# A change to a kernel

A Trainium2 kernel in Tile. Each change is traced through the code before it is run; then its result is given, and at the end why.

## The inputs

From the reference program:

~~~python
kernel_name = 'mk_recurrent_d1_jaxref_r8_b58ba0'
_drawn_inputs = setup_inputs
def setup_inputs(seed: int=0):
    np.random.seed(seed)
    _w = jnp.asarray
    def _L0_attn_setup():
        import jax, jax.numpy as jnp
        import numpy as np
        EMBED_DIM = 256
        NUM_HEADS = 32
        HEAD_DIM = EMBED_DIM // NUM_HEADS
        BATCH = 2
        SEQ_LEN = 256
        key = jax.random.key(seed)
        ks = jax.random.split(key, 5)
        scale = 1.0 / np.sqrt(EMBED_DIM)
        x = jax.random.normal(ks[0], (BATCH, SEQ_LEN, EMBED_DIM), dtype=jnp.float32)
        Wq = jax.random.normal(ks[1], (EMBED_DIM, EMBED_DIM), dtype=jnp.float32) * scale
        Wk = jax.random.normal(ks[2], (EMBED_DIM, EMBED_DIM), dtype=jnp.float32) * scale
        Wv = jax.random.normal(ks[3], (EMBED_DIM, EMBED_DIM), dtype=jnp.float32) * scale
        Wo = jax.random.normal(ks[4], (EMBED_DIM, EMBED_DIM), dtype=jnp.float32) * scale
        return {'x': x, 'Wq': Wq, 'Wk': Wk, 'Wv': Wv, 'Wo': Wo}
    _L0_attn_in = _L0_attn_setup()
    def _L0_ffn_setup():
        import jax, jax.numpy as jnp
        import numpy as np
        N_GROUP = 8
        TOPK_GROUP = 3
        TOP_K = 6
        ROUTED_SCALE = 1.0
        key = jax.random.key(seed)
        ks = jax.random.split(key, 8)
        B, S, H, I, E = (2, 256, 256, 128, 32)
        SI = 2 * I
        s = 0.02
        return {'hidden_states': jax.random.normal(ks[0], (B, S, H), jnp.float32), 'gate_weight': jax.random.normal(ks[1], (E, H), jnp.float32) * s, 'w1': jax.random.normal(ks[2], (E, I, H), jnp.float32) * s, 'w2': jax.random.normal(ks[3], (E, H, I), jnp.float32) * s, 'w3': jax.random.normal(ks[4], (E, I, H), jnp.float32) * s, 'sw1': jax.random.normal(ks[5], (SI, H), jnp.float32) * s, 'sw2': jax.random.normal(ks[6], (H, SI), jnp.float32) * s, 'sw3': jax.random.normal(ks[7], (SI, H), jnp.float32) * s}
    _L0_ffn_in = _L0_ffn_setup()
    _d = {'L0_attn_x': _L0_attn_in['x'], 'L0_attn_Wq': _L0_attn_in['Wq'], 'L0_attn_Wk': _L0_attn_in['Wk'], 'L0_attn_Wv': _L0_attn_in['Wv'], 'L0_attn_Wo': _L0_attn_in['Wo'], 'L0_ffn_gate_weight': _L0_ffn_in['gate_weight'], 'L0_ffn_w1': _L0_ffn_in['w1'], 'L0_ffn_w2': _L0_ffn_in['w2'], 'L0_ffn_w3': _L0_ffn_in['w3'], 'L0_ffn_sw1': _L0_ffn_in['sw1'], 'L0_ffn_sw2': _L0_ffn_in['sw2'], 'L0_ffn_sw3': _L0_ffn_in['sw3']}
    _x0 = _d['L0_attn_x']
    _d['L0_attn_x'] = jax.random.normal(jax.random.fold_in(jax.random.key(seed), 1), (8, 512, 256), dtype=_x0.dtype)
    del _x0
    return _d
def setup_inputs(seed=0):
    import zlib
    import numpy as np
    out = dict(_drawn_inputs(seed))
    spreads = {}
    factors = {'L0_attn_Wq': 7.196,
     'L0_attn_Wk': 7.267,
     'L0_attn_Wv': 7.167,
     'L0_attn_Wo': 7.189,
     'L0_ffn_gate_weight': 8.0,
     'L0_ffn_w1': 8.0,
     'L0_ffn_w2': 8.0,
     'L0_ffn_w3': 8.0,
     'L0_ffn_sw1': 7.606,
     'L0_ffn_sw2': 7.551,
     'L0_ffn_sw3': 7.53}
    for name, (base, spread) in spreads.items():
        noise = np.random.default_rng([zlib.crc32(name.encode()), seed]).standard_normal(out[name].shape)
        drawn = base * np.exp(spread * noise) if base else spread * noise
        out[name] = jnp.asarray(drawn.astype(out[name].dtype))
    for name, factor in factors.items():
        out[name] = (out[name] * factor).astype(out[name].dtype)
    return out
~~~

## The kernel

This version passes the check below.

~~~python
import math
from contextlib import ExitStack
import concourse.bass as bass
import concourse.tile as tile
from concourse import mybir
from concourse._compat import with_exitstack
from concourse.bass import ds
from concourse.masks import make_identity
F32 = mybir.dt.float32
F16 = mybir.dt.float16
I32 = mybir.dt.int32
AF = mybir.ActivationFunctionType
ALU = mybir.AluOpType
AX = mybir.AxisListType
PSUM = bass.MemoryType.PSUM
MARKS = {}
PROXY = lambda e: e
def mark(i, label):
    MARKS[i.ins.name] = label
    return i
DRAM = bass.MemoryType.DRAM
P = 128
H = 256
T = 4096
NE = 32
NG = 8
K = 6
GT = 4
NGRP = T // (P * GT)
BLOCKS = [1, 2, 2, 2, 1]
CAPS = [128, 256, 256, 256, 128]
LOW = [64, 128, 128, 128, 64]
BUF = [0, 1, 2, 1, 0]
BIG = 262144.0
NEG = -1.0e30
LOWEST = -3.0e38
MARK = 3.0e38
WS = 16.0
IWS = 1.0 / 16.0
HS = 1.0 / 256.0
GS = 0.25
SM = 16.0 / math.sqrt(8.0)
TRIPLE = ((0, 0), (0, 1), (1, 0))
@with_exitstack
def moe_attention_kernel(ctx: ExitStack, tc: tile.TileContext, x, gate, wall, sw13, sw2, aw, out):
    nc = tc.nc
    V, A, G, PE, SP = map(PROXY, (nc.vector, nc.scalar, nc.gpsimd, nc.tensor, nc.sync))
    NB = len(BLOCKS)
    first = [sum(BLOCKS[:b]) for b in range(NB)]
    const = ctx.enter_context(tc.tile_pool(name="const", bufs=1))
    dram = ctx.enter_context(tc.tile_pool(name="dram", bufs=1, space=DRAM))
    def ct(shape, dtype, name):
        return const.tile(shape, dtype, tag=name, name=name)
    ident = ct([P, P], F16, "ident")
    tri = ct([P, P], F16, "tri")
    ones = ct([P, P], F16, "ones")
    mhalf = ct([P, GT], F32, "mhalf")
    base = ct([P, NB, NE], F16, "base")
    flag = ct([P, NB], F32, "flag")
    gw = ct([P, 2, 2, NE], F16, "gw")
    Wh = [ct([P, 2, 768], F16, f"W{e}") for e in range(NE)]
    SW = ct([P, 2, 1024], F16, "SW")
    SW2 = ct([P, 2, 512], F16, "SW2")
    xnT = [ct([P, 4, 512], F16, f"xnT{g}") for g in range(NGRP)]
    M = [ct([P, 2, 2, H], F16, f"M{g}") for g in range(NGRP)]
    wk = ct([P, NGRP, GT, K], F32, "wk")
    gidx = ct([P, NGRP, GT, K], I32, "gidx")
    gdat = ct([P, GT, 16], F32, "gdat")
    edat = ct([P, GT, 34], F32, "edat")
    xs = [dram.tile([NE * CAPS[b], 512], F16, name=f"xs{b}") for b in range(max(BUF) + 1)]
    xs = [xs[i] for i in BUF]
    ys = [dram.tile([NE * CAPS[b], H], F32, name=f"ys{b}") for b in range(NB)]
    comb = dram.tile([NGRP, P, GT, NE], F32, name="comb")
    psA = ctx.enter_context(tc.tile_pool(name="psA", bufs=2, space=PSUM))
    psY = ctx.enter_context(tc.tile_pool(name="psY", bufs=2, space=PSUM))
    psB = ctx.enter_context(tc.tile_pool(name="psB", bufs=4, space=PSUM))
    def bg(shape, dtype, name):
        return psB.tile(shape, dtype, tag="bg", name=name)
    main = ExitStack()
    moe = main.enter_context(tc.tile_pool(name="moe", bufs=2))
    early = ExitStack()
    ep = early.enter_context(tc.tile_pool(name="early", bufs=2))
    rp = early.enter_context(tc.tile_pool(name="route", bufs=1))
    make_identity(nc, ident)
    V.memset(ones, 1.0)
    V.memset(tri, 1.0)
    G.affine_select(out=tri, in_=tri, compare_op=ALU.is_gt, fill=0.0, base=0, pattern=[[1, P]], channel_multiplier=-1)
    V.memset(mhalf, -0.5)
    V.memset(flag, 0.0)
    V.memset(gdat, LOWEST)
    V.memset(edat, LOWEST)
    bi = rp.tile([P, NE], I32, name="bi")
    G.iota(bi, pattern=[[1, NE]], base=0, channel_multiplier=0)
    for b in range(NB):
        V.tensor_scalar(base[:, b, :], bi, CAPS[b] / P, None, ALU.mult)
    zero = Wh[NE - 1][:, 1, :512]
    V.memset(zero, 0.0)
    def split(hi, lo, src, scale):
        A.activation(hi, src, AF.Copy, scale=scale)
        V.scalar_tensor_tensor(lo, src, scale, hi, ALU.mult, ALU.subtract)
    def zero_rows(b, eng, after=None):
        n = CAPS[b] - LOW[b]
        v = xs[b].rearrange("(e r) f -> r e f", e=NE)
        with ExitStack() as st:
            if after is not None:
                st.enter_context(tc.issue_after(after.ins))
            for q in range(NE // 4):
                mark(eng.dma_start(v[LOW[b] :, q * 4 : q * 4 + 4, :], zero[:n].unsqueeze(1).to_broadcast([n, 4, 512])), f"Z{b}")
    def load_small():
        g32 = ep.tile([P, 2, NE], F32, tag="wst", name="g32", bufs=3)
        SP.dma_start(g32, gate)
        split(gw[:, 0], gw[:, 1], g32, WS)
    XS, XN = {}, {}
    def norm(g):
        xsg = ep.tile([P, GT, 512], F16, tag="XS", name=f"XS{g}", bufs=3)
        XS[g] = xsg
        xt = xnT[g].rearrange("p a b -> p (a b)").bitcast(F32).rearrange("p (t h) -> p t h", t=GT)
        mv = rp.tile([P, GT, 2], F32, tag="mv", name="mv", bufs=2)
        rs = rp.tile([P, GT], F32, tag="rs", name="rs", bufs=2)
        nb = rp.tile([P, GT], F32, tag="nb", name="nb", bufs=2)
        for h in range(2):
            two = slice(h * 2, h * 2 + 2)
            for t in range(h * 2, h * 2 + 2):
                st = rp.tile([P, 6], F32, tag="st", name="st", bufs=2)
                mark(V.bn_stats(st, xt[:, t, :]), f"N{g}")
                V.bn_aggr(mv[:, t, :], st)
            V.tensor_scalar(rs[:, two], mv[:, two, 1], 1e-5, None, ALU.add)
            G.tensor_tensor(rs[:, two], rs[:, two], mhalf[:, :2], ALU.pow)
            V.scalar_tensor_tensor(nb[:, two], mv[:, two, 0], -1.0, rs[:, two], ALU.mult, ALU.mult)
            for t in range(h * 2, h * 2 + 2):
                A.activation(xsg[:, t, :H], xt[:, t, :], AF.Identity, bias=nb[:, t : t + 1], scale=rs[:, t : t + 1])
                xn = rp.tile([P, H], F32, tag="xn", name="xn", bufs=2)
                A.activation(xn, xt[:, t, :], AF.Identity, bias=nb[:, t : t + 1], scale=rs[:, t : t + 1])
                V.tensor_tensor(xsg[:, t, H:], xn, xsg[:, t, :H], ALU.subtract)
    def load_x(g, n):
        xt = xnT[g].rearrange("p a b -> p (a b)").bitcast(F32).rearrange("p (t h) -> p t h", t=GT)
        for t in range(0, GT, n):
            r = (g * GT + t) * P
            mark(SP.dma_start(xt[:, t : t + n, :], x[r : r + n * P, :].rearrange("(t p) h -> p t h", p=P)), f"X{g}")
    SEL = {}
    def route(b, g):
        gi = g - first[b]
        xsg = XS[g]
        for h in range(2):
            tp = bg([P, 4, 256], F16, f"tp{g}_{h}")
            for t in range(2):
                for c in range(4):
                    PE.transpose(tp[:, c, t * P : t * P + P], xsg[:, h * 2 + t, c * P : c * P + P], ident)
            A.copy(xnT[g][:, :, h * 256 : h * 256 + 256], tp)
        lp = bg([P, GT, NE], F32, f"lp{g}")
        for t in range(GT):
            n = 0
            for c in range(2):
                for xh, wh in TRIPLE:
                    PE.matmul(lp[:, t, :], xnT[g][:, xh * 2 + c, t * P : t * P + P], gw[:, wh, c, :], start=(n == 0), stop=(n == 5))
                    n += 1
        V.tensor_reduce(gdat[:, :, :NG], lp.rearrange("p t (g i) -> p t g i", g=NG), AX.X, ALU.max)
        m8 = rp.tile([P, GT, 8], F32, tag="m8", name="m8")
        gsel = rp.tile([P, GT, 16], F32, tag="sel", name="gsel")
        nmx = rp.tile([P, GT], F32, tag="nmx", name="nmx")
        for t in range(GT):
            V.max(m8[:, t, :], gdat[:, t, :NG])
        V.tensor_scalar(nmx, m8[:, :, 0], -IWS, None, ALU.mult)
        V.memset(m8[:, :, 3:], LOWEST)
        for t in range(GT):
            V.match_replace(gsel[:, t, :], m8[:, t, :], gdat[:, t, :], MARK)
        pen = rp.tile([P, GT, NG], F32, tag="pen", name="pen")
        V.tensor_scalar(pen, gsel[:, :, :NG], 1e38, NEG, ALU.is_lt, ALU.mult)
        V.tensor_tensor(
            edat[:, :, :NE].rearrange("p t (g i) -> p t g i", g=NG),
            lp.rearrange("p t (g i) -> p t g i", g=NG),
            pen.unsqueeze(3).to_broadcast([P, GT, NG, NE // NG]),
            ALU.add,
        )
        e8 = rp.tile([P, GT, 8], F32, tag="e8", name="e8")
        esel = rp.tile([P, GT, 34], F32, tag="sel", name="esel")
        for t in range(GT):
            V.max(e8[:, t, :], edat[:, t, :NE])
        V.memset(e8[:, :, K:], LOWEST)
        for t in range(GT):
            V.match_replace(esel[:, t, :], e8[:, t, :], edat[:, t, :], MARK)
        S = ep.tile([P, GT, NE], F16, tag="S", name=f"S{g}", bufs=max(BLOCKS) + 1)
        SEL[g] = S
        V.tensor_scalar(S, esel[:, :, :NE], 1e38, None, ALU.is_gt)
        rk = bg([P, GT, NE], F32, f"rk{g}")
        done = [base[:, b, :]] + [SEL[q][:, t, :] for q in range(first[b], g) for t in range(GT)]
        for t in range(GT):
            PE.matmul(rk[:, t, :], tri, S[:, t, :], start=True, stop=False)
            for n, s in enumerate(done):
                PE.matmul(rk[:, t, :], ones, s, start=False, stop=(n == len(done) - 1))
            done.append(S[:, t, :])
        cap = CAPS[b]
        pos = rp.tile([P, GT, NE], F32, tag="pos", name="pos")
        V.scalar_tensor_tensor(pos, rk, 1.0, S, ALU.add, ALU.mult)
        p8 = rp.tile([P, GT, 8], F32, tag="p8", name="p8")
        for t in range(GT):
            mark(V.max(p8[:, t, :], pos[:, t, :]), f"R{g}")
        six = ep.tile([P, GT, K], I32, tag="six", name=f"six{g}")
        V.tensor_scalar(six, p8[:, :, :K], -1.0, None, ALU.add)
        V.tensor_scalar(gidx[:, g], p8[:, :, :K], -1.0, float(NE * cap - 1), ALU.add, ALU.min)
        scat = []
        for t in range(GT):
            for k in range(K):
                i = G.indirect_dma_start(
                    out=xs[b][:], out_offset=bass.IndirectOffsetOnAxis(ap=six[:, t, k : k + 1], axis=0),
                    in_=xsg[:, t, :], in_offset=None, bounds_check=NE * cap - 1, oob_is_err=False,
                )
                scat.append(mark(i, f'S{g}'))
        for n, i in enumerate(scat):
            for q in SCAT.setdefault(b, []) + scat[:n]:
                tc.declare_no_dep(i.ins, q.ins, reason="each scatter writes rows of its own")
        SCAT[b] += scat
        ex = rp.tile([P, GT, NE], F32, tag="ex", name="ex")
        z = rp.tile([P, GT], F32, tag="z", name="z")
        for t in range(GT):
            A.activation(ex[:, t, :], lp[:, t, :], AF.Exp, bias=nmx[:, t : t + 1], scale=IWS, accum_out=z[:, t : t + 1])
        V.reciprocal(z, z)
        V.tensor_tensor(ex, ex, z.unsqueeze(2).to_broadcast([P, GT, NE]), ALU.mult)
        V.tensor_tensor(ex, ex, S, ALU.mult)
        V.tensor_reduce(z, ex, AX.X, ALU.add)
        V.tensor_scalar(z, z, 1e-20, None, ALU.add)
        V.reciprocal(z, z)
        V.tensor_tensor(ex, ex, z.unsqueeze(2).to_broadcast([P, GT, NE]), ALU.mult)
        SP.dma_start(comb[g], ex)
        for t in range(GT):
            eq = rp.tile([P, K, NE], F32, tag="eq", name="eq")
            V.tensor_tensor(
                eq, pos[:, t, :].unsqueeze(1).to_broadcast([P, K, NE]), p8[:, t, :K].unsqueeze(2).to_broadcast([P, K, NE]), ALU.is_equal
            )
            V.tensor_tensor(eq, eq, ex[:, t, :].unsqueeze(1).to_broadcast([P, K, NE]), ALU.mult)
            V.tensor_reduce(wk[:, g, t, :], eq, AX.X, ALU.add)
        if gi == BLOCKS[b] - 1:
            cn = bg([P, NE], F32, f"cn{b}")
            todo = [(SEL[q], t) for q in range(first[b], g + 1) for t in range(GT)]
            for n, (s, t) in enumerate(todo):
                PE.matmul(cn, ones, s[:, t, :], start=(n == 0), stop=(n == len(todo) - 1))
            c1 = rp.tile([P, NE], F32, tag="c1", name="c1")
            c2 = rp.tile([P, NE], F32, tag="c2", name="c2")
            V.tensor_scalar(c1, cn, float(cap), None, ALU.is_gt)
            V.tensor_scalar(c2, cn, float(LOW[b]), None, ALU.is_lt)
            V.tensor_tensor(c1, c1, c2, ALU.add)
            V.tensor_reduce(flag[:, b : b + 1], c1, AX.X, ALU.add)
    SCAT = {}
    XL = {}
    WL = {}
    AW = {}
    def attention_weights():
        AW["w"] = ep.tile([P, 2, 4, 2, H], F16, tag="aw", name="aw", bufs=1)
        for i in range(4):
            t32 = ep.tile([P, 2, H], F32, tag="wst", name=f"aw{i}", bufs=3)
            SP.dma_start(t32, aw[:, i])
            split(AW["w"][:, 0, i], AW["w"][:, 1, i], t32, 1.0)
    def shared_weights():
        for i in range(2):
            t32 = ep.tile([P, 512], F32, tag="wst", name=f"sw{i}", bufs=3)
            SP.dma_start(t32, sw13[:, i])
            split(SW[:, 0, i * 512 : i * 512 + 512], SW[:, 1, i * 512 : i * 512 + 512], t32, WS)
        t32 = ep.tile([P, 512], F32, tag="wst", name="sw2", bufs=3)
        SP.dma_start(t32, sw2)
        split(SW2[:, 0], SW2[:, 1], t32, WS)
    def expert_weights(e):
        w32 = ep.tile([P, 768], F32, tag="wst", name=f"w{e}", bufs=3)
        WL[e] = mark(SP.dma_start(w32, wall[:, e]), f'W')
        split(Wh[e][:, 0], Wh[e][:, 1], w32, WS)
    def product(dst, lhs, rhs):
        for m in range(2):
            n = 0
            for c in range(2):
                for a, b in TRIPLE:
                    PE.matmul(dst[:, m, :], lhs(a, c, m), rhs(b, c), start=(n == 0), stop=(n == 5))
                    n += 1
    def attention(g):
        w = AW["w"]
        xsg = XS[g]
        def hl(name):
            return ep.tile([P, 2, 2, H], F16, tag="hl", name=name, bufs=1)
        ps = bg([P, 2, H], F32, f"G{g}")
        for m in range(2):
            n = 0
            for t in range(GT):
                for a, b in TRIPLE:
                    PE.matmul(ps[:, m, :], xsg[:, t, a * H + m * P : a * H + m * P + P], xsg[:, t, b * H : b * H + H], start=(n == 0), stop=(n == 11))
                    n += 1
        gm = hl("gm")
        split(gm[:, 0], gm[:, 1], ps, GS)
        ps = bg([P, 2, H], F32, f"T{g}")
        product(ps, lambda a, c, m: gm[:, a, c, m * P : m * P + P], lambda b, c: w[:, b, 1, c, :])
        t1 = hl("t1")
        split(t1[:, 0], t1[:, 1], ps, GS)
        ps = bg([P, 2, H], F32, f"S{g}")
        product(ps, lambda a, c, m: w[:, a, 0, c, m * P : m * P + P], lambda b, c: t1[:, b, c, :])
        mx = rp.tile([P, 2], F32, tag="mx", name="mx")
        mark(V.tensor_reduce(mx, ps, AX.X, ALU.max), f'A{g}')
        V.tensor_scalar(mx, mx, -SM, None, ALU.mult)
        sm = rp.tile([P, 2], F32, tag="sm", name="sm")
        for m in range(2):
            A.activation(ps[:, m, :], ps[:, m, :], AF.Exp, bias=mx[:, m : m + 1], scale=SM, accum_out=sm[:, m : m + 1])
        V.reciprocal(sm, sm)
        am = hl("am")
        for m in range(2):
            A.activation(am[:, 0, m, :], ps[:, m, :], AF.Copy, scale=sm[:, m : m + 1])
            V.scalar_tensor_tensor(am[:, 1, m, :], ps[:, m, :], sm[:, m : m + 1], am[:, 0, m, :], ALU.mult, ALU.subtract)
        ps = bg([P, 2, H], F32, f"U{g}")
        product(ps, lambda a, c, m: am[:, a, c, m * P : m * P + P], lambda b, c: w[:, b, 3, c, :])
        um = hl("um")
        split(um[:, 0], um[:, 1], ps, 1.0)
        ps = bg([P, 2, H], F32, f"M{g}")
        product(ps, lambda a, c, m: w[:, a, 2, c, m * P : m * P + P], lambda b, c: um[:, b, c, :])
        split(M[g][:, 0], M[g][:, 1], ps, 1.0)
    def layer1(ps1, ps3, w, xt):
        for m, ps in ((0, ps1), (1, ps3)):
            i = 0
            for c in range(2):
                for a, b in TRIPLE:
                    PE.matmul(ps, w(a, c, m), xt(b, c), start=(i == 0), stop=(i == 5))
                    i += 1
    def gated(pool, ps1, ps3, n, hi, lo, tag):
        s = pool.tile([P, n], F32, tag=f"{tag}s", name="s")
        A.activation(s, ps1, AF.Silu, scale=IWS)
        h = pool.tile([P, n], F32, tag=f"{tag}h", name="h")
        V.scalar_tensor_tensor(h, ps3, HS, s, ALU.mult, ALU.mult)
        A.copy(hi, h)
        V.tensor_tensor(lo, h, hi, ALU.subtract)
    def unit(b, u):
        cap = CAPS[b]
        ws = [Wh[(u * 256 + j * P) // cap] for j in range(2)]
        rows = slice(u * 256, u * 256 + 256)
        xt = moe.tile([P, 4, 256], F16, tag="xt", name=f"xt{b}_{u}", bufs=3)
        mark(SP.dma_start_transpose(out=xt[:], in_=xs[b][rows, :]), f"T{b}")
        ps = psA.tile([P, 2, 256], F32, tag="a", name=f"a{b}_{u}")
        for o in range(0, 256, cap):
            w = ws[o // P]
            layer1(
                ps[:, 0, o : o + cap], ps[:, 1, o : o + cap],
                lambda a, c, m: w[:, a, c * 256 + m * P : c * 256 + m * P + P],
                lambda a, c: xt[:, a * 2 + c, o : o + cap],
            )
        hh = moe.tile([P, 2, 256], F16, tag="hh", name="hh")
        gated(moe, ps[:, 0, :], ps[:, 1, :], 256, hh[:, 0, :], hh[:, 1, :], "m")
        py = psY.tile([P, 2, H], F32, tag="y", name=f"y{b}_{u}")
        for j in range(2):
            for n, (a, q) in enumerate(TRIPLE):
                PE.matmul(py[:, j, :], hh[:, a, j * P : j * P + P], ws[j][:, q, 512:], start=(n == 0), stop=(n == 2))
        yt = moe.tile([P, 2, H], F32, tag="yt", name="yt")
        mark(A.copy(yt, py), f"Y{b}")
        SP.dma_start(ys[b][rows, :].rearrange("(j p) h -> p j h", p=P), yt)
    def shared(pool, xt, name):
        sh = pool.tile([P, 2, 2, 512], F16, tag="sh", name=f"sh{name}")
        for j in range(2):
            p1 = bg([P, 512], F32, f"s1{name}_{j}")
            p3 = bg([P, 512], F32, f"s3{name}_{j}")
            layer1(p1, p3, lambda a, c, m: SW[:, a, c * 512 + m * 256 + j * P : c * 512 + m * 256 + j * P + P], lambda a, c: xt[:, a * 2 + c, :])
            gated(pool, p1, p3, 512, sh[:, j, 0, :], sh[:, j, 1, :], "s")
        return sh
    def outer(ps, xt, sh, m, t):
        n = 0
        for j in range(2):
            for a, q in TRIPLE:
                PE.matmul(ps[:, 0, :], sh[:, j, a, t * P : t * P + P], SW2[:, q, j * H : j * H + H], start=(n == 0), stop=(n == 5))
                n += 1
        n = 0
        for c in range(2):
            for a, q in TRIPLE:
                PE.matmul(ps[:, 1, :], xt[:, a * 2 + c, t * P : t * P + P], m[:, q, c, :], start=(n == 0), stop=(n == 5))
                n += 1
    def combine(b, g):
        sh = shared(late, xnT[g], f"c{g}")
        xr = late.tile([P, GT, H], F32, tag="xr", name=f"xr{g}")
        SP.dma_start(xr, x[g * 512 : g * 512 + 512, :].rearrange("(t p) h -> p t h", p=P))
        for t in range(GT):
            gt = late.tile([P, K, H], F32, tag="gt", name=f"gt{g}_{t}")
            for k in range(K):
                mark(G.indirect_dma_start(
                    out=gt[:, k, :], out_offset=None, in_=ys[b][:],
                    in_offset=bass.IndirectOffsetOnAxis(ap=gidx[:, g, t, k : k + 1], axis=0),
                ), f"G{g}")
            ps = bg([P, 2, H], F32, f"o{g}_{t}")
            outer(ps, xnT[g], sh, M[g], t)
            acc = late.tile([P, H], F32, tag="acc", name="acc")
            prev = ps[:, 0, :]
            for k in range(K):
                V.scalar_tensor_tensor(acc, gt[:, k, :], wk[:, g, t, k : k + 1], prev, ALU.mult, ALU.add)
                prev = acc
            finish(acc, ps, xr[:, t, :])
            if t == GT - 1:
                SP.dma_start(out[g * 512 : g * 512 + 512, :].rearrange("(t p) h -> p t h", p=P), xr)
            yield
    def finish(acc, ps, xr):
        A.activation(acc, acc, AF.Silu)
        V.tensor_tensor(acc, acc, ps[:, 1, :], ALU.mult)
        V.tensor_tensor(xr, acc, xr, ALU.add)
    def routes(b):
        for g in range(first[b], first[b] + BLOCKS[b]):
            if g + 1 < NGRP:
                norm(g + 1)
            route(b, g)
            if g == 0:
                for e in range(LEAD):
                    expert_weights(e)
                zero_rows(1, SP)
                attention_weights()
            attention(g)
    def units(b, n0, n1, tiles=None, every=2):
        for u in range(n0, n1):
            if b == 0:
                for e in range(2 * u + LEAD, min(2 * u + LEAD + 2, NE)):
                    expert_weights(e)
            unit(b, u)
            if tiles is not None and u % every == every - 1:
                next(tiles, None)
    LEAD = 6
    NU = [NE * c // 256 for c in CAPS]
    load_x(0, 1)
    load_small()
    load_x(1, 2)
    norm(0)
    zero_rows(0, G)
    load_x(2, 4)
    routes(0)
    load_x(3, 4)
    routes(1)
    units(0, 0, NU[0])
    zero_rows(2, SP, WL[20])
    for g in range(4, NGRP):
        load_x(g, 4)
    routes(2)
    units(1, 0, NU[1])
    routes(3)
    routes(4)
    shared_weights()
    units(2, 0, 16)
    early.close()
    lates = ExitStack()
    late = lates.enter_context(tc.tile_pool(name="late", bufs=2))
    tiles = (i for b in range(NB) for g in range(first[b], first[b] + BLOCKS[b]) for i in combine(b, g))
    units(2, 16, NU[2], tiles)
    units(3, 0, 24, tiles)
    units(3, 24, NU[3])
    units(4, 0, NU[4], tiles)
    for _ in tiles:
        pass
    lates.close()
    main.close()
_INS = ["x", "gate", "wall", "sw13", "sw2", "aw"]
def kernel(**inputs):
    import numpy as _np
    import concourse.bacc as _bacc
    import concourse.tile as _tile
    from concourse import mybir as _mybir
    from concourse.bass_utils import run_bass_kernel_spmd as _run
    g = {k: _np.asarray(v) for k, v in inputs.items()}
    x = _np.ascontiguousarray(g["L0_attn_x"]).reshape(T, H)
    def chunks(w):
        return w.reshape(2, P, -1).transpose(1, 0, 2)
    gate = chunks(g["L0_ffn_gate_weight"].T)
    w1 = g["L0_ffn_w1"].transpose(2, 0, 1).reshape(2, P, NE, P)
    w3 = g["L0_ffn_w3"].transpose(2, 0, 1).reshape(2, P, NE, P)
    w13 = _np.stack([w1, w3], axis=0).transpose(2, 3, 1, 0, 4).reshape(P, NE, 512)
    w2 = g["L0_ffn_w2"].transpose(2, 0, 1)
    wall = _np.concatenate([w13, w2], axis=2)
    s1, s3 = chunks(g["L0_ffn_sw1"].T), chunks(g["L0_ffn_sw3"].T)
    sw13 = _np.concatenate([s1, s3], axis=2)
    sw2 = chunks(g["L0_ffn_sw2"].T).reshape(P, 512)
    aw = _np.stack([chunks(g["L0_attn_Wq"]), chunks(g["L0_attn_Wk"]), chunks(g["L0_attn_Wv"].T), chunks(g["L0_attn_Wo"])], axis=1)
    data = dict(x=x, gate=gate, wall=wall, sw13=sw13, sw2=sw2, aw=aw)
    nc = _bacc.Bacc("TRN2", target_bir_lowering=False, num_devices=1)
    arrays, args = {}, []
    for name in _INS:
        a = _np.ascontiguousarray(data[name])
        arrays[f"in_{name}"] = a
        args.append(nc.dram_tensor(f"in_{name}", a.shape, _mybir.dt.from_np(a.dtype), kind="ExternalInput").ap())
    o = nc.dram_tensor("out_0", (T, H), F32, kind="ExternalOutput").ap()
    with _tile.TileContext(nc, schedule_with_timeline_sim=True) as tc:
        moe_attention_kernel(tc, *args, o)
    r = _run(nc, [arrays], core_ids=[0])
    return r.results[0]["out_0"].reshape(8, 512, H)
~~~

## The check

Each version is built for the chip and then run in the instruction-level simulator with its race detector on. The run must end, and the outputs must be finite and agree with the reference within bounds. A version can fail by a data race, a semaphore race, a deadlock, NaN or inf, wrong values, a read of memory that it has not written, or a refusal by the build. The simulator fills memory that was never written with NaN and refuses most reads of bytes that still belong to an earlier tile. Tile gives a tile its slot at its first write; tiles of one tag take their slots in the order in which the code first writes them, while other ready work may be reordered; a deadlock over slots is found when the kernel is built.

## Change 1, to the kernel above

~~~diff
--- before.py
+++ after.py
@@ -13,11 +13,6 @@
 ALU = mybir.AluOpType
 AX = mybir.AxisListType
 PSUM = bass.MemoryType.PSUM
-MARKS = {}
-PROXY = lambda e: e
-def mark(i, label):
-    MARKS[i.ins.name] = label
-    return i
 DRAM = bass.MemoryType.DRAM
 P = 128
 H = 256
@@ -44,7 +39,7 @@
 @with_exitstack
 def moe_attention_kernel(ctx: ExitStack, tc: tile.TileContext, x, gate, wall, sw13, sw2, aw, out):
     nc = tc.nc
-    V, A, G, PE, SP = map(PROXY, (nc.vector, nc.scalar, nc.gpsimd, nc.tensor, nc.sync))
+    V, A, G, PE, SP = nc.vector, nc.scalar, nc.gpsimd, nc.tensor, nc.sync
     NB = len(BLOCKS)
     first = [sum(BLOCKS[:b]) for b in range(NB)]
     const = ctx.enter_context(tc.tile_pool(name="const", bufs=1))
@@ -56,6 +51,7 @@
     ones = ct([P, P], F16, "ones")
     mhalf = ct([P, GT], F32, "mhalf")
     base = ct([P, NB, NE], F16, "base")
+    lim = ct([P, NB, NE], F16, "lim")
     flag = ct([P, NB], F32, "flag")
     gw = ct([P, 2, 2, NE], F16, "gw")
     Wh = [ct([P, 2, 768], F16, f"W{e}") for e in range(NE)]
@@ -93,19 +89,21 @@
     G.iota(bi, pattern=[[1, NE]], base=0, channel_multiplier=0)
     for b in range(NB):
         V.tensor_scalar(base[:, b, :], bi, CAPS[b] / P, None, ALU.mult)
+        V.tensor_scalar(lim[:, b, :], bi, 1.0, float(CAPS[b]), ALU.add, ALU.mult)
     zero = Wh[NE - 1][:, 1, :512]
     V.memset(zero, 0.0)
     def split(hi, lo, src, scale):
         A.activation(hi, src, AF.Copy, scale=scale)
         V.scalar_tensor_tensor(lo, src, scale, hi, ALU.mult, ALU.subtract)
     def zero_rows(b, eng, after=None):
-        n = CAPS[b] - LOW[b]
         v = xs[b].rearrange("(e r) f -> r e f", e=NE)
         with ExitStack() as st:
             if after is not None:
                 st.enter_context(tc.issue_after(after.ins))
-            for q in range(NE // 4):
-                mark(eng.dma_start(v[LOW[b] :, q * 4 : q * 4 + 4, :], zero[:n].unsqueeze(1).to_broadcast([n, 4, 512])), f"Z{b}")
+            for r in range(LOW[b], CAPS[b], P):
+                n = min(P, CAPS[b] - r)
+                for q in range(NE // 4):
+                    eng.dma_start(v[r : r + n, q * 4 : q * 4 + 4, :], zero[:n].unsqueeze(1).to_broadcast([n, 4, 512]))
     def load_small():
         g32 = ep.tile([P, 2, NE], F32, tag="wst", name="g32", bufs=3)
         SP.dma_start(g32, gate)
@@ -122,7 +120,7 @@
             two = slice(h * 2, h * 2 + 2)
             for t in range(h * 2, h * 2 + 2):
                 st = rp.tile([P, 6], F32, tag="st", name="st", bufs=2)
-                mark(V.bn_stats(st, xt[:, t, :]), f"N{g}")
+                V.bn_stats(st, xt[:, t, :])
                 V.bn_aggr(mv[:, t, :], st)
             V.tensor_scalar(rs[:, two], mv[:, two, 1], 1e-5, None, ALU.add)
             G.tensor_tensor(rs[:, two], rs[:, two], mhalf[:, :2], ALU.pow)
@@ -136,7 +134,7 @@
         xt = xnT[g].rearrange("p a b -> p (a b)").bitcast(F32).rearrange("p (t h) -> p t h", t=GT)
         for t in range(0, GT, n):
             r = (g * GT + t) * P
-            mark(SP.dma_start(xt[:, t : t + n, :], x[r : r + n * P, :].rearrange("(t p) h -> p t h", p=P)), f"X{g}")
+            SP.dma_start(xt[:, t : t + n, :], x[r : r + n * P, :].rearrange("(t p) h -> p t h", p=P))
     SEL = {}
     def route(b, g):
         gi = g - first[b]
@@ -192,9 +190,12 @@
         cap = CAPS[b]
         pos = rp.tile([P, GT, NE], F32, tag="pos", name="pos")
         V.scalar_tensor_tensor(pos, rk, 1.0, S, ALU.add, ALU.mult)
+        beyond = rp.tile([P, GT, NE], F32, tag="sel", name="beyond")
+        V.tensor_tensor(beyond, pos, lim[:, b, :].unsqueeze(1).to_broadcast([P, GT, NE]), ALU.is_gt)
+        V.scalar_tensor_tensor(pos, beyond, BIG, pos, ALU.mult, ALU.add)
         p8 = rp.tile([P, GT, 8], F32, tag="p8", name="p8")
         for t in range(GT):
-            mark(V.max(p8[:, t, :], pos[:, t, :]), f"R{g}")
+            V.max(p8[:, t, :], pos[:, t, :])
         six = ep.tile([P, GT, K], I32, tag="six", name=f"six{g}")
         V.tensor_scalar(six, p8[:, :, :K], -1.0, None, ALU.add)
         V.tensor_scalar(gidx[:, g], p8[:, :, :K], -1.0, float(NE * cap - 1), ALU.add, ALU.min)
@@ -205,7 +206,7 @@
                     out=xs[b][:], out_offset=bass.IndirectOffsetOnAxis(ap=six[:, t, k : k + 1], axis=0),
                     in_=xsg[:, t, :], in_offset=None, bounds_check=NE * cap - 1, oob_is_err=False,
                 )
-                scat.append(mark(i, f'S{g}'))
+                scat.append(i)
         for n, i in enumerate(scat):
             for q in SCAT.setdefault(b, []) + scat[:n]:
                 tc.declare_no_dep(i.ins, q.ins, reason="each scatter writes rows of its own")
@@ -234,12 +235,8 @@
             todo = [(SEL[q], t) for q in range(first[b], g + 1) for t in range(GT)]
             for n, (s, t) in enumerate(todo):
                 PE.matmul(cn, ones, s[:, t, :], start=(n == 0), stop=(n == len(todo) - 1))
-            c1 = rp.tile([P, NE], F32, tag="c1", name="c1")
-            c2 = rp.tile([P, NE], F32, tag="c2", name="c2")
-            V.tensor_scalar(c1, cn, float(cap), None, ALU.is_gt)
-            V.tensor_scalar(c2, cn, float(LOW[b]), None, ALU.is_lt)
-            V.tensor_tensor(c1, c1, c2, ALU.add)
-            V.tensor_reduce(flag[:, b : b + 1], c1, AX.X, ALU.add)
+            V.tensor_reduce(flag[:, b : b + 1], cn, AX.X, ALU.max)
+            V.tensor_scalar(flag[:, b : b + 1], flag[:, b : b + 1], float(cap), None, ALU.is_gt)
     SCAT = {}
     XL = {}
     WL = {}
@@ -260,7 +257,7 @@
         split(SW2[:, 0], SW2[:, 1], t32, WS)
     def expert_weights(e):
         w32 = ep.tile([P, 768], F32, tag="wst", name=f"w{e}", bufs=3)
-        WL[e] = mark(SP.dma_start(w32, wall[:, e]), f'W')
+        WL[e] = SP.dma_start(w32, wall[:, e])
         split(Wh[e][:, 0], Wh[e][:, 1], w32, WS)
     def product(dst, lhs, rhs):
         for m in range(2):
@@ -290,7 +287,7 @@
         ps = bg([P, 2, H], F32, f"S{g}")
         product(ps, lambda a, c, m: w[:, a, 0, c, m * P : m * P + P], lambda b, c: t1[:, b, c, :])
         mx = rp.tile([P, 2], F32, tag="mx", name="mx")
-        mark(V.tensor_reduce(mx, ps, AX.X, ALU.max), f'A{g}')
+        V.tensor_reduce(mx, ps, AX.X, ALU.max)
         V.tensor_scalar(mx, mx, -SM, None, ALU.mult)
         sm = rp.tile([P, 2], F32, tag="sm", name="sm")
         for m in range(2):
@@ -314,10 +311,10 @@
                 for a, b in TRIPLE:
                     PE.matmul(ps, w(a, c, m), xt(b, c), start=(i == 0), stop=(i == 5))
                     i += 1
-    def gated(pool, ps1, ps3, n, hi, lo, tag):
-        s = pool.tile([P, n], F32, tag=f"{tag}s", name="s")
+    def gated(pool, ps1, ps3, n, hi, lo, tag, bufs):
+        s = pool.tile([P, n], F32, tag=tag, name="s", bufs=bufs)
         A.activation(s, ps1, AF.Silu, scale=IWS)
-        h = pool.tile([P, n], F32, tag=f"{tag}h", name="h")
+        h = pool.tile([P, n], F32, tag=tag, name="h", bufs=bufs)
         V.scalar_tensor_tensor(h, ps3, HS, s, ALU.mult, ALU.mult)
         A.copy(hi, h)
         V.tensor_tensor(lo, h, hi, ALU.subtract)
@@ -326,7 +323,7 @@
         ws = [Wh[(u * 256 + j * P) // cap] for j in range(2)]
         rows = slice(u * 256, u * 256 + 256)
         xt = moe.tile([P, 4, 256], F16, tag="xt", name=f"xt{b}_{u}", bufs=3)
-        mark(SP.dma_start_transpose(out=xt[:], in_=xs[b][rows, :]), f"T{b}")
+        SP.dma_start_transpose(out=xt[:], in_=xs[b][rows, :])
         ps = psA.tile([P, 2, 256], F32, tag="a", name=f"a{b}_{u}")
         for o in range(0, 256, cap):
             w = ws[o // P]
@@ -336,13 +333,13 @@
                 lambda a, c: xt[:, a * 2 + c, o : o + cap],
             )
         hh = moe.tile([P, 2, 256], F16, tag="hh", name="hh")
-        gated(moe, ps[:, 0, :], ps[:, 1, :], 256, hh[:, 0, :], hh[:, 1, :], "m")
+        gated(moe, ps[:, 0, :], ps[:, 1, :], 256, hh[:, 0, :], hh[:, 1, :], "m", 4)
         py = psY.tile([P, 2, H], F32, tag="y", name=f"y{b}_{u}")
         for j in range(2):
             for n, (a, q) in enumerate(TRIPLE):
                 PE.matmul(py[:, j, :], hh[:, a, j * P : j * P + P], ws[j][:, q, 512:], start=(n == 0), stop=(n == 2))
         yt = moe.tile([P, 2, H], F32, tag="yt", name="yt")
-        mark(A.copy(yt, py), f"Y{b}")
+        A.copy(yt, py)
         SP.dma_start(ys[b][rows, :].rearrange("(j p) h -> p j h", p=P), yt)
     def shared(pool, xt, name):
         sh = pool.tile([P, 2, 2, 512], F16, tag="sh", name=f"sh{name}")
@@ -350,7 +347,7 @@
             p1 = bg([P, 512], F32, f"s1{name}_{j}")
             p3 = bg([P, 512], F32, f"s3{name}_{j}")
             layer1(p1, p3, lambda a, c, m: SW[:, a, c * 512 + m * 256 + j * P : c * 512 + m * 256 + j * P + P], lambda a, c: xt[:, a * 2 + c, :])
-            gated(pool, p1, p3, 512, sh[:, j, 0, :], sh[:, j, 1, :], "s")
+            gated(pool, p1, p3, 512, sh[:, j, 0, :], sh[:, j, 1, :], "g", 3)
         return sh
     def outer(ps, xt, sh, m, t):
         n = 0
@@ -370,10 +367,10 @@
         for t in range(GT):
             gt = late.tile([P, K, H], F32, tag="gt", name=f"gt{g}_{t}")
             for k in range(K):
-                mark(G.indirect_dma_start(
+                G.indirect_dma_start(
                     out=gt[:, k, :], out_offset=None, in_=ys[b][:],
                     in_offset=bass.IndirectOffsetOnAxis(ap=gidx[:, g, t, k : k + 1], axis=0),
-                ), f"G{g}")
+                )
             ps = bg([P, 2, H], F32, f"o{g}_{t}")
             outer(ps, xnT[g], sh, M[g], t)
             acc = late.tile([P, H], F32, tag="acc", name="acc")
@@ -440,6 +437,49 @@
     for _ in tiles:
         pass
     lates.close()
+    def dense(sp, g):
+        xt = sp.tile([P, 4, 512], F16, name="xt")
+        m = sp.tile([P, 2, 2, H], F16, name="m")
+        wt = sp.tile([P, GT, NE], F32, name="wt")
+        acc = sp.tile([P, GT, H], F32, name="acc")
+        xr = sp.tile([P, GT, H], F32, name="xr")
+        SP.dma_start(xt, dx[ds(g, 1)].rearrange("g p a t -> p (g a) t"))
+        SP.dma_start(m, dm[ds(g, 1)].rearrange("g p a c h -> p (g a) c h"))
+        SP.dma_start(wt, comb[ds(g, 1)].rearrange("g p t e -> p (g t) e"))
+        SP.dma_start(xr, x.rearrange("(g t p) h -> g p t h", p=P, t=GT)[ds(g, 1)].rearrange("g p t h -> p (g t) h"))
+        V.memset(acc, 0.0)
+        for e in range(NE):
+            w = Wh[e]
+            p1 = bg([P, 512], F32, "p1")
+            p3 = bg([P, 512], F32, "p3")
+            layer1(p1, p3, lambda a, c, m: w[:, a, c * 256 + m * P : c * 256 + m * P + P], lambda a, c: xt[:, a * 2 + c, :])
+            hh = sp.tile([P, 2, 512], F16, tag="hh", name="hh")
+            gated(sp, p1, p3, 512, hh[:, 0, :], hh[:, 1, :], "d", 3)
+            for t in range(GT):
+                py = bg([P, H], F32, "py")
+                for n, (a, q) in enumerate(TRIPLE):
+                    PE.matmul(py, hh[:, a, t * P : t * P + P], w[:, q, 512:], start=(n == 0), stop=(n == 2))
+                V.scalar_tensor_tensor(acc[:, t, :], py, wt[:, t, e : e + 1], acc[:, t, :], ALU.mult, ALU.add)
+        sh = shared(sp, xt, "d")
+        for t in range(GT):
+            ps = bg([P, 2, H], F32, "od")
+            outer(ps, xt, sh, m, t)
+            V.tensor_tensor(acc[:, t, :], acc[:, t, :], ps[:, 0, :], ALU.add)
+            finish(acc[:, t, :], ps, xr[:, t, :])
+        SP.dma_start(out.rearrange("(g t p) h -> g p t h", p=P, t=GT)[ds(g, 1)].rearrange("g p t h -> p (g t) h"), xr)
+    over = const.tile([P, 1], I32, tag="over", name="over")
+    V.tensor_reduce(flag[:, :1], flag, AX.X, ALU.max)
+    V.tensor_copy(over, flag[:, :1])
+    n_over = nc.values_load(over[0:1, 0:1], min_val=0, max_val=1, skip_runtime_bounds_check_because="a comparison's result")
+    dx = dram.tile([NGRP, P, 4, 512], F16, name="dx")
+    dm = dram.tile([NGRP, P, 2, 2, H], F16, name="dm")
+    with tc.If(n_over > 0):
+        with tc.tile_pool(name="dense", bufs=1) as sp:
+            for g in range(NGRP):
+                SP.dma_start(dx[g], xnT[g])
+                SP.dma_start(dm[g], M[g])
+            with tc.For_i(0, NGRP, 1) as g:
+                dense(sp, g)
     main.close()
 _INS = ["x", "gate", "wall", "sw13", "sw2", "aw"]
 def kernel(**inputs):
~~~

### Trace

1. The hunks, in order.
 - `MARKS`, `PROXY` and `mark` go; engines are bound directly.
 - `lim` [P,5,32] F16 is added to const and filled from `bi`.
 - `zero_rows` gains a row loop.
 - `route` gains `beyond` (tag "sel") and a second write of `pos`.
 - The flag loses `c1`/`c2` and becomes max, then is_gt.
 - `gated` uses one tag for `s` and `h`: "m" with 4 slots, "g" with 3, "d" with 3.
 - A tail adds `over`, `dx`, `dm`, a loaded register, and an `If` with pool "dense" and a `For_i`.

2. Is any `mark` left behind? The old calls carry labels Z, N, X, R, S, W, A, T, Y and G. The diff rewrites all ten. `WL[e] = SP.dma_start(...)` still yields an object with `.ins`, which `zero_rows(2, SP, WL[20])` reads. `ds` is imported.

3. Zeroed rows. For b=0, `range(64,128,128)` gives r=64 and n=64. For b=1 and b=2, `range(128,256,128)` gives r=128 and n=128. Eight DMAs each, over the same rows as `v[LOW[b]:]`. Nothing has moved.

4. `lim`. `(bi + 1) * cap` gives 128 to 4096 for cap 128 and 256 to 8192 for cap 256. Every value is a small integer times a power of two, so F16 holds it exactly. `base` is read from the same `bi`. It is written before any route reads it.

5. Does `beyond` disturb good tokens? `rk` is e*cap plus the earlier count, since `base` times 128 ones gives e*cap. `pos` is that plus one for selected experts, else 0.
 - Expert 0, first token: pos 1, lim 128, result 0.
 - Expert 31, cap 256, full: pos 8192, lim 8192, is_gt gives 0.
 - One token over: 8193 > 8192, so BIG is added. The index is 270336, above the bound 8191, and the scatter drops it through `oob_is_err=False`. `gidx` is clamped to 8191.
 All sums are below 2^24. The in-place `pos` update reads and writes the same element in equal layout. Inputs are F32 and a broadcast F16, all in SBUF at partition 0, legal on VectorE.

6. Tag "sel", one slot: `gsel`, `esel`, `beyond`. `pen` reads `gsel` before `esel` is written. `S` reads `esel`, and `pos` depends on `S`, so `esel` is finished before `beyond`. The next `gsel` waits for the `pos` update. No cycle arises. Size 512 B is under the existing 544 B.

7. Flag. `V.tensor_reduce(flag[:, b:b+1], cn, AX.X, ALU.max)` reads one PSUM operand and writes F32; the next line compares it with cap. The columns were memset and each is rewritten once. The dropped LOW test fed only `flag`, which nothing read before, so results do not depend on it. Rows between the count and LOW are treated as before: never scattered, and their outputs are never gathered.

8. Could shared tags deadlock? Unit: `s0`→slot 0, `h0`→1, `s1`→2, `h1`→3, `s2`→0 once `h0` is computed. With 3 slots: `s0`→0, `h0`→1, `s1`→2, `h1`→0, which needs `s0` released by the computation of `h0`; `s2`→1 needs `h0` released by its `hi` and `lo` readers. Every release lies earlier in code order and waits on no later tile. This holds for "g" and "d".

9. Space, per partition, padded to 32 B.
 - const large: Wh 98304, SW 4096, SW2 2048, xnT 32768, M 16384 = 153600.
 - const small: ident, tri, ones 768; mhalf 32; base 320; lim 320; flag 32; gw 256; wk 768; gidx 768; gdat 256; edat 544; over 32 = 4096. Const is 157696.
 - moe: xt 6144, hh 2048, m 4096, yt 4096 = 16384.
 - early: wst 9216, XS 12288, S 768, six 192, aw 8192, hl 2048 = 32704.
 - route: bi 128, mv/rs/nb/st 256, xn 2048, m8 128, sel 544, nmx 32, pen 128, e8 128, pos 512, p8 128, ex 512, z 32, eq 768, mx 32, sm 32 = 5408.
 The sum is 212192. The Trainium skill's SBUF page gives about 208 KiB usable, about 212,800 B, leaving about 600 B. The old sum was 212096: growth is 352 minus the 256 of `c1`/`c2`, or 96 B.

10. Other phases. late: sh 8192, xr 8192, gt 12288, acc 2048, g 6144 = 36864, below the 38112 of early plus route. dense: xt 4096, m 2048, wt 512, acc 4096, xr 4096, hh 2048, d 6144, sh 4096, g 6144 = 33280; with const and moe that is 207360. It fits. PSUM stays at 2+2+4 banks, and each `bg` tile in `dense` is at most 2048 B.

11. Does `over`, created late in the lowest pool, upset placement? The passing code already creates moe tags (`xt`, `hh`) after the early pools opened above it, so late tags in a lower pool are placed.

12. The tail's values. `V.tensor_reduce(flag[:, :1], flag, ...)` overlaps its input at one element. That output comes only after the five inputs are folded. `over` is converted from 0.0 or 1.0 to I32. `values_load` is within 0..1, and its Tile dependency on `over` is recorded like any read.

13. Is the `If` taken? The old kernel had no overflow protection: position cap+1 would land in the next expert's first row. It passes, which suggests every count is within cap; then the flag is 0 and the body is skipped. The printed lines do not give the counts.

14. The body must still build, and be right if entered. `dx[g]` takes xnT's [P,4,512] and `dm[g]` takes M's [P,2,2,H]. `ds(g, 1)` leaves a size-1 axis folded into `(g a)` or `(g t)`, giving [P,4,512], [P,2,2,H], [P,4,32] and [P,4,256], equal to the tiles. `comb[g]` is written in every route. The lambda's `m` shadows the tile `m` only inside the lambda; `outer` gets the tile. `acc` is memset before accumulation. Each VectorE operation takes at most one PSUM tensor. `Wh` is fully loaded; `zero` in Wh[31] was overwritten by `expert_weights(31)`.

15. PSUM slots in `dense`: `p1` and `p3` are released by `gated`, and each `py` by its accumulation. Four slots cycle without a hold. Ordering of dx writes before dynamic reads, and of `out` rewrites, is generated by Tile; whether it covers the plain DRAM tensor `out` is not printed, but it matters only if the branch runs.

16. Weighing. No certain fault appears. The leading risks are a build refusal over the margin of about 600 B or over the dynamic slices in the `If`, then a trap in the branch if counts overflow. The riskiest new access is the `pos` rewrite, which the comparison against an exact `lim` keeps inert for in-range tokens. The forecast is a pass.

Verdict before the run: it passes the check (chance of passing: 86 in 100).

### Result

The version passed the check.

## Why change 1 passed

A near version deadlocked:

~~~text
DeadlockException: Deadlock detected!
Tile shd_10715 (needed by I-10734, InstTensorCopy from kernel.py::318) is waiting for a slot of tag 'sh' of pool 'dense' (bufs=1); all of that tag's slots are held by h_10732.
If the tiles on a line above must be live at the same time, raise bufs= for their tag or give some of them another tag.
  line 512, in kernel: with _tile.TileContext(nc, schedule_with_timeline_sim=True) as tc:
~~~

From that version to this one (the hunks that bear on the fault; 17 others are left out):

~~~diff
--- before.py
+++ after.py
@@ -311,8 +312,8 @@
                     PE.matmul(ps, w(a, c, m), xt(b, c), start=(i == 0), stop=(i == 5))
                     i += 1
-    def gated(pool, ps1, ps3, n, hi, lo, tag):
-        s = pool.tile([P, n], F32, tag=f"{tag}s", name="s")
+    def gated(pool, ps1, ps3, n, hi, lo, tag, bufs):
+        s = pool.tile([P, n], F32, tag=tag, name="s", bufs=bufs)
         A.activation(s, ps1, AF.Silu, scale=IWS)
-        h = pool.tile([P, n], F32, tag=f"{tag}h", name="h")
+        h = pool.tile([P, n], F32, tag=tag, name="h", bufs=bufs)
         V.scalar_tensor_tensor(h, ps3, HS, s, ALU.mult, ALU.mult)
         A.copy(hi, h)
@@ -347,5 +348,5 @@
             p3 = bg([P, 512], F32, f"s3{name}_{j}")
             layer1(p1, p3, lambda a, c, m: SW[:, a, c * 512 + m * 256 + j * P : c * 512 + m * 256 + j * P + P], lambda a, c: xt[:, a * 2 + c, :])
-            gated(pool, p1, p3, 512, sh[:, j, 0, :], sh[:, j, 1, :], "s")
+            gated(pool, p1, p3, 512, sh[:, j, 0, :], sh[:, j, 1, :], "g", 3)
         return sh
     def outer(ps, xt, sh, m, t):
~~~

The easiest place to break is inside `dense`, where `shared` runs in a pool with `bufs=1`. `sh = pool.tile(..., tag="sh", ...)` gets its slot only at its first write, `A.copy(hi, h)`, while `h` is still being read. That first write therefore needs `h` and `sh` live together.

In the near version `gated` tagged `h` as `f"{tag}h"`, and `shared` passed `"s"`, so `h` also carried the tag `sh`. The message shows exactly that: `shd_10715` waits for a slot of tag `sh` of pool `dense` (bufs=1), held by `h_10732`. The waiting I-10734 is that copy: the message puts it at line 318, which the hunk header makes `A.copy(hi, h)`. It would release `h` only after running, and it cannot run without the slot.

The new lines `h = pool.tile([P, n], F32, tag=tag, name="h", bufs=bufs)` and `gated(pool, p1, p3, 512, ..., "g", 3)` move `s` and `h` to tag `g`, leaving `sh` to one tile. The starting kernel has the same name collision, but only in `late`, where `bufs=2` gives the second tile a slot.

The rule comes from the message and from slots being given at first write. The deadlock was found at build, so nothing reached a chip.

The trace in hindsight. Step 8 decides it, yet it checks only the rotation inside `g`, `d` and `m` and never notices the old `f"{tag}h"` clash with `sh`.

Its words "waits on no later tile" are false: the first `h` is released after `A.copy(hi, h)`, which is the first write of the later tile `sh` (or `hh`). That wait closes because those tiles have other tags.

Step 7 says that each flag column is rewritten once, but the new code writes it twice, by the max and then by the comparison in place; the result is the same. The space totals 212192, 36864 and 207360 recount correctly. Step 11 rests on a guess about the allocator and step 13 on counts that are not printed. The pass settles that the version builds, including the margin of about 600 B and the dynamic slices. Whether the `If` body ever ran is not shown; its overflow path is not run as far as the printed result tells.

To carry over. When a helper builds tags from a prefix, list the resulting names beside the caller's own tags in each pool. Where two coincide, count the tiles live at the first write against that tag's `bufs` in that pool, especially when the helper is reused in a pool with `bufs=1`.
